# A change to a kernel

A Trainium2 kernel in Tile. Each change is traced through the code before it is run; then its result is given, and at the end why.

## The reference

~~~python
import numpy as np
import jax
import jax.numpy as jnp
def _softmax(x, axis=-1):
    return jax.nn.softmax(x, axis=axis)
def _gelu(x):
    return jax.nn.gelu(x, approximate=True)
def _silu(x):
    return jax.nn.silu(x)
def _sigmoid(x):
    return jax.nn.sigmoid(x)
def _layernorm(x, axis=-1, eps=1e-05):
    m = jnp.mean(x, axis=axis, keepdims=True)
    v = jnp.var(x, axis=axis, keepdims=True)
    return (x - m) / jnp.sqrt(v + eps)
def _scatter_add(tgt, idx, src, axis=0):
    return tgt.at[idx].add(src)
def _segment_sum(src, seg, n):
    return jax.ops.segment_sum(src, seg, n)
kernel_name = 'mk_cond_resid_d1_seqx_r2_f87d8e'
def setup_inputs(seed: int=0):
    np.random.seed(seed)
    _w = jnp.asarray
    def _rec_inputs():
        import jax
        import jax.numpy as jnp
        _rk = jax.random.key(seed)
        x = -7.109e-05 + 0.9999 * jax.random.normal(jax.random.fold_in(_rk, 1), (128, 128, 1024), jnp.float32)
        _lenS = 128 - jax.random.randint(jax.random.fold_in(_rk, 7), (128,), 0, max(1, 128 // 4) + 1, jnp.int32)
        _lenS2 = 128 - jax.random.randint(jax.random.fold_in(_rk, 8), (128,), 0, max(1, 128 // 4) + 1, jnp.int32)
        itok_B_0_7 = jax.random.randint(jax.random.fold_in(_rk, 11), (128,), 0, 8, jnp.int32)
        return (x, itok_B_0_7)
    x, itok_B_0_7 = _rec_inputs()
    def _L0_cond_setup():
        import jax, jax.numpy as jnp
        import numpy as np
        B, C, D, T, N_SUBJECTS = (128, 128, 128, 1024, 8)
        key = jax.random.key(seed)
        kx, ks, kw = jax.random.split(key, 3)
        x = jax.random.normal(kx, (B, C, T), dtype=jnp.float32)
        subjects = jax.random.randint(ks, (B,), 0, N_SUBJECTS, dtype=jnp.int64)
        weights = jax.random.normal(kw, (N_SUBJECTS, C, D), dtype=jnp.float32) * (1.0 / C ** 0.5)
        return {'x': x, 'subjects': subjects, 'weights': weights}
    _L0_cond_all = _L0_cond_setup()
    _L0_cond_in = {k: v for k, v in _L0_cond_all.items() if k in ('weights',)}
    del _L0_cond_all
    return {'x': x, 'itok_B_0_7': itok_B_0_7, 'L0_cond_weights': _L0_cond_in['weights']}
def reference(x, itok_B_0_7, L0_cond_weights):
    import jax
    import jax.numpy as jnp
    def _L0_cond_ref(x, subjects, weights):
        import jax, jax.numpy as jnp
        import numpy as np
        B, C, D, T, N_SUBJECTS = (128, 128, 128, 1024, 8)
        w = weights[subjects]
        out = jnp.einsum('bct,bcd->bdt', x, w)
        return out
    x = x + _L0_cond_ref(x, itok_B_0_7, L0_cond_weights)
    return x
_drawn_inputs = setup_inputs
def setup_inputs(seed=0):
    import zlib
    import numpy as np
    out = dict(_drawn_inputs(seed))
    spreads = {}
    factors = {}
    for name, (base, spread) in spreads.items():
        noise = np.random.default_rng([zlib.crc32(name.encode()), seed]).standard_normal(out[name].shape)
        drawn = base * np.exp(spread * noise) if base else spread * noise
        out[name] = jnp.asarray(drawn.astype(out[name].dtype))
    for name, factor in factors.items():
        out[name] = (out[name] * factor).astype(out[name].dtype)
    return out
~~~

## The kernel

This version passes the check below.

~~~python
from contextlib import ExitStack
import concourse.bass as bass
import concourse.tile as tile
from concourse import mybir
from concourse._compat import with_exitstack
F32 = mybir.dt.float32
I32 = mybir.dt.int32
ALU = mybir.AluOpType
H = 2
P = 2
R = 2
N = 512
IN = 4
OUT = 8
BEHIND = 3
EARLY = 8
LAST = 8
PAIR = 2
WHOLE = 12
DMA = 16
IDLE = 8
ROWS = 4
ALIGN = 4096
QUEUES = {mybir.EngineType.SP: "qSPDynamicHW", mybir.EngineType.Activation: "qActDynamicHW"}
def transfer(nc, engine, out, in_):
    later, nc._always_lower_symbolic_ap = nc._always_lower_symbolic_ap, False
    ins, outs = engine.lower_ap_dma(in_), engine.lower_ap_dma(out)
    nc._always_lower_symbolic_ap = later
    return engine.add_instruction(
        mybir.InstDMACopy(
            name=nc.get_next_instruction_name(),
            engine=engine.engine,
            ins=ins,
            outs=outs,
            mode="Copy",
            cce_op=ALU.bypass,
            queue=QUEUES[engine.engine],
        )
    )
@with_exitstack
def kernel_body(
    ctx: ExitStack,
    tc: tile.TileContext,
    x: bass.AP,
    subjects: bass.AP,
    weights: bass.AP,
    out: bass.AP,
):
    nc = tc.nc
    B, C, T = x.shape
    S, _, D = weights.shape
    A = C // R
    Q = P * H
    NT = B // Q
    SIZE = R * T
    BANKS = SIZE // N
    def sbuf(name, *shape, dtype=F32):
        return ctx.enter_context(nc.sbuf_tensor(name, list(shape), dtype)).ap()
    same = sbuf("same", C, 1, R * D)
    index = sbuf("index", 1, B + 2 * Q, dtype=I32)
    ws = [[sbuf(f"w{u}{p}", C, 1, R * D) for p in range(P)] for u in range(1)]
    room = -(nc.sbuf_base + -nc.sbuf_base % 32) % ALIGN
    if room:
        sbuf("room", C, room // 4)
    x_in = sbuf("x_in", C, IN * P * SIZE)
    x_out = sbuf("x_out", C, OUT * P * SIZE)
    w_all = sbuf("w_all", C, S, R * D)
    ws += [[sbuf(f"w{u}{p}", C, 1, R * D) for p in range(P)] for u in range(1, 2)]
    w_raw = x_out[:A, (OUT * P - 1) * SIZE :]
    zeros = x_out[:, (OUT * P - 2) * SIZE : (OUT * P - 2) * SIZE + N]
    given, near, wrap = (
        x_out[:1, (OUT * P - 3) * SIZE + k * B : (OUT * P - 3) * SIZE + (k + 1) * B].bitcast(I32)
        for k in range(3)
    )
    ps = [
        ctx.enter_context(nc.psum_tensor(f"ps{p}", [C, BANKS, N], F32)).ap() for p in range(P)
    ]
    s_given = tc.alloc_semaphore("s_given")
    s_wall = tc.alloc_semaphore("s_wall")
    s_index = tc.alloc_semaphore("s_index")
    s_zeros = tc.alloc_semaphore("s_zeros")
    s_same = tc.alloc_semaphore("s_same")
    s_sort = tc.alloc_semaphore("s_sort")
    s_product = tc.alloc_semaphore("s_product")
    s_eaten = tc.alloc_semaphore("s_eaten")
    s_added = tc.alloc_semaphore("s_added")
    s_ready = tc.alloc_semaphore("s_ready")
    s_free = tc.alloc_semaphore("s_free")
    s_go = tc.alloc_semaphore("s_go")
    s_room = tc.alloc_semaphore("s_room")
    s_in = [tc.alloc_semaphore(f"s_in{k}") for k in range(IN)]
    s_out = [tc.alloc_semaphore(f"s_out{k}") for k in range(OUT)]
    stores = [(i, 1) for i in range(NT - WHOLE)]
    stores += [(i, PAIR) for i in range(NT - WHOLE, NT, PAIR)]
    stored, counts = {}, [0] * OUT
    for i, n in stores:
        counts[i % OUT] += DMA
        stored[i] = (n, counts[i % OUT])
    def load(i, p):
        at = (i % IN * P + p) * SIZE
        transfer(
            nc,
            nc.scalar,
            x_in[:, at : at + SIZE].rearrange("c (o f) -> c o f", o=1),
            x[i * Q : (i + 1) * Q].rearrange("(h p) (b r) t -> p h b (r t)", p=P, r=ROWS)[p],
        ).then_inc(s_in[i % IN], DMA)
    def store(i, n):
        at = i % OUT * P * SIZE
        return transfer(
            nc,
            nc.sync,
            out[i * Q : (i + n) * Q].rearrange("(g h) (a r) t -> (h a) g (r t)", h=H, r=R),
            x_out[:, at : at + n * P * SIZE].rearrange("a (o f) -> a o f", o=1),
        )
    def subjects_of(at):
        _, subject = nc.values_load_multi_w_load_instructions(
            index[0:1, at],
            engines=[mybir.EngineType.DVE],
            min_val=0,
            max_val=S - 1,
            skip_runtime_bounds_check_because="the index is clamped on the chip above",
        )
        return subject
    def place(u, subject):
        return [
            nc.vector.tensor_tensor(
                ws[u][p][h * A : (h + 1) * A],
                w_all[h * A : (h + 1) * A, bass.ds(subject[h * P + p], 1), :],
                same[h * A : (h + 1) * A],
                ALU.add,
            )
            for p in range(P)
            for h in range(H)
        ]
    def multiply(i):
        nc.tensor.wait_ge(s_go, 1).then_inc(s_go, -1)
        nc.tensor.wait_ge(s_ready, 1).then_inc(s_ready, -1)
        for b in range(BANKS):
            if b % 2 == 0:
                nc.tensor.wait_ge(s_free, 1).then_inc(s_free, -1)
            e, t = divmod(b * N, T)
            for r in range(R):
                for p in range(P):
                    for h in range(H):
                        rows = slice(h * A, (h + 1) * A)
                        at = (i % IN * P + p) * SIZE + r * T + t
                        mm = nc.tensor.matmul(
                            ps[h][p * A : (p + 1) * A, b],
                            ws[i % 2][p][rows, 0, r * D + e * A : r * D + (e + 1) * A],
                            x_in[rows, at : at + N],
                            start=r == 0,
                            stop=r == R - 1,
                        )
            if b % 2 == 1:
                mm.then_inc(s_product, 1)
    def copy(slot, p, half):
        at = slot * (P * SIZE) + (p * SIZE + half * T)
        return nc.vector.tensor_copy(
            x_out[:, bass.ds(at, T)],
            ps[p][:, half * (T // N) : (half + 1) * (T // N)].rearrange("d b n -> d (b n)"),
        )
    def sort(h):
        nc.vector.tensor_copy(
            w_all[h * A : (h + 1) * A].rearrange("c s (r e a) -> c (s r) e a", r=R, e=R),
            w_raw.rearrange("c (g a e) -> c g e a", a=D // R, e=R),
        ).then_inc(s_sort, 1)
    with tc.tile_critical():
        transfer(
            nc,
            nc.scalar,
            w_raw.rearrange("a (s f) -> a s f", s=S),
            weights.rearrange("s (a r) d -> a s (r d)", r=R),
        ).then_inc(s_wall, DMA)
        nc.sync.dma_start(given, subjects.rearrange("(o b) -> o b", o=1)).then_inc(s_given, DMA)
        nc.vector.memset(zeros, 0.0).then_inc(s_zeros, 1)
        nc.tensor.wait_ge(s_zeros, 1)
        for _ in range(IDLE):
            nc.tensor.matmul(ps[P - 1][:, BANKS - 1], zeros[:, :D], zeros, start=True, stop=True)
        nc.vector.memset(index[:, B:], 0).then_inc(s_index, 1)
        nc.gpsimd.wait_ge(s_zeros, 1)
        for h in range(H):
            if h:
                nc.gpsimd.wait_ge(s_same, h)
            nc.gpsimd.affine_select(
                same[:, 0, :],
                same[:, 0, :] if h else zeros[:, : R * D],
                [[2 * C, R], [-2 * C, R], [-1, A]],
                ALU.not_equal,
                1.0,
                base=-h * A,
                channel_multiplier=1,
            ).then_inc(s_same, 1)
        for i in range(NT):
            if i >= IN:
                nc.scalar.wait_ge(s_eaten, i - IN + 1)
            for p in range(P):
                load(i, p)
        nc.vector.wait_ge(s_given, DMA)
        nc.vector.tensor_scalar(near, given, -S, S - 1, ALU.max, ALU.min).then_inc(s_index, 1)
        nc.vector.wait_ge(s_index, 2)
        nc.vector.tensor_scalar(wrap, near, 0, S, ALU.is_lt, ALU.mult).then_inc(s_index, 1)
        nc.vector.wait_ge(s_index, 3)
        nc.vector.tensor_tensor(index[:, :B], near, wrap, ALU.add).then_inc(s_index, 1)
        nc.gpsimd.wait_ge(s_zeros, 1).then_inc(s_room, OUT)
        for i in range(NT):
            if i - OUT in stored:
                n, count = stored[i - OUT]
                nc.gpsimd.wait_ge(s_out[i % OUT], count).then_inc(s_room, n)
            nc.gpsimd.wait_ge(s_in[i % IN], DMA * P * (i // IN + 1)).then_inc(s_ready, 1)
        for i, n in stores[:-1]:
            nc.sync.wait_ge(s_added, i + n + (BEHIND if EARLY <= i < NT - LAST else 0))
            store(i, n).then_inc(s_out[i % OUT], DMA)
        nc.vector.wait_ge(s_index, 4)
        subject = subjects_of(slice(0, 2 * Q))
        nc.vector.wait_ge(s_wall, DMA)
        for h in range(H):
            sort(h)
        nc.vector.wait_ge(s_sort, H)
        nc.vector.wait_ge(s_same, H)
        for u in range(2):
            placed = place(u, subject[u * Q : (u + 1) * Q])
            placed[0].then_inc(s_free, 1)
            placed[-1].then_inc(s_go, 1)
        with nc.vector.Fori(0, NT // 2) as turn:
            for u in range(2):
                subject = subjects_of(bass.ds(turn * (2 * Q) + (u + 2) * Q, Q))
                slot = (turn * 2 + u) % OUT
                nc.vector.wait_ge(s_room, 1).then_inc(s_room, -1)
                for half in range(2):
                    nc.vector.wait_ge(s_product, 1).then_inc(s_product, -1)
                    for p in range(P):
                        copied = copy(slot, p, half)
                        if half and not p:
                            copied.then_inc(s_eaten, 1)
                    copied.then_inc(s_free, 1)
                placed = place(u, subject)
                placed[0].then_inc(s_added, 1)
                placed[-1].then_inc(s_go, 1)
        with nc.tensor.Fori(0, NT // IN):
            for i in range(IN):
                multiply(i)
    with tc.tile_critical() as waits:
        for i, n in stores[:-1]:
            if i >= NT - OUT:
                nc.scalar.wait_ge(s_out[i % OUT], stored[i][1])
    last = store(*stores[-1])
    tc.add_manual_dep(
        last.ins,
        waits.name,
        mybir.DependencyInfo(mybir.DependencyClass.NoSync, mybir.DependencyReason.SCHED_ONLY),
        reason="the end of the program waits for it",
    )
_INS = ["x", "itok_B_0_7", "L0_cond_weights"]
_OUTS = [((128, 128, 1024), "float32")]
def kernel(**inputs):
    import numpy as _np
    import concourse.bacc as _bacc
    import concourse.tile as _tile
    from concourse import mybir as _mybir
    from concourse.bass_utils import run_bass_kernel_spmd as _run
    nc = _bacc.Bacc("TRN2", target_bir_lowering=False, num_devices=1)
    arrays, args = {}, []
    for name in _INS:
        a = _np.ascontiguousarray(inputs[name])
        arrays[f"in_{name}_dram"] = a
        args.append(nc.dram_tensor(f"in_{name}_dram", a.shape, _mybir.dt.from_np(a.dtype), kind="ExternalInput").ap())
    for i, (shape, dtype) in enumerate(_OUTS):
        dt = _mybir.dt.from_np(_np.dtype(dtype))
        args.append(nc.dram_tensor(f"out_{i}_dram", shape, dt, kind="ExternalOutput").ap())
    with _tile.TileContext(nc) as tc:
        kernel_body(tc, *args)
    r = _run(nc, [arrays], core_ids=[0])
    return r.results[0]["out_0_dram"]
~~~

## The check

Each version is built for the chip and then run in the instruction-level simulator with its race detector on. The run must end, and the outputs must be finite and agree with the reference within bounds. A version can fail by a data race, a semaphore race, a deadlock, NaN or inf, wrong values, a read of memory that it has not written, or a refusal by the build. The simulator fills memory that was never written with NaN and refuses most reads of bytes that still belong to an earlier tile. Tile gives a tile its slot at its first write; tiles of one tag take their slots in the order in which the code first writes them, while other ready work may be reordered; a deadlock over slots is found when the kernel is built.

## Change 1, to the kernel above

~~~diff
--- before.py
+++ after.py
@@ -12,14 +12,11 @@
 N = 512
 IN = 4
 OUT = 8
-BEHIND = 3
-EARLY = 8
-LAST = 8
 PAIR = 2
 WHOLE = 12
 DMA = 16
-IDLE = 8
-ROWS = 4
+IDLE = 6
+ROWS = 8
 ALIGN = 4096
 QUEUES = {mybir.EngineType.SP: "qSPDynamicHW", mybir.EngineType.Activation: "qActDynamicHW"}
 def transfer(nc, engine, out, in_):
@@ -57,6 +54,7 @@
     def sbuf(name, *shape, dtype=F32):
         return ctx.enter_context(nc.sbuf_tensor(name, list(shape), dtype)).ap()
     same = sbuf("same", C, 1, R * D)
+    mark = sbuf("mark", 1, 1)
     index = sbuf("index", 1, B + 2 * Q, dtype=I32)
     ws = [[sbuf(f"w{u}{p}", C, 1, R * D) for p in range(P)] for u in range(1)]
     room = -(nc.sbuf_base + -nc.sbuf_base % 32) % ALIGN
@@ -66,7 +64,8 @@
     x_out = sbuf("x_out", C, OUT * P * SIZE)
     w_all = sbuf("w_all", C, S, R * D)
     ws += [[sbuf(f"w{u}{p}", C, 1, R * D) for p in range(P)] for u in range(1, 2)]
-    w_raw = x_out[:A, (OUT * P - 1) * SIZE :]
+    w_raw = x_out[:, (OUT * P - 1) * SIZE : (OUT * P - 1) * SIZE + S * D]
+    pick = x_out[:, (OUT * P - 1) * SIZE + S * D :].rearrange("c (r p) -> c r p", p=C)[:, :R]
     zeros = x_out[:, (OUT * P - 2) * SIZE : (OUT * P - 2) * SIZE + N]
     given, near, wrap = (
         x_out[:1, (OUT * P - 3) * SIZE + k * B : (OUT * P - 3) * SIZE + (k + 1) * B].bitcast(I32)
@@ -80,14 +79,16 @@
     s_index = tc.alloc_semaphore("s_index")
     s_zeros = tc.alloc_semaphore("s_zeros")
     s_same = tc.alloc_semaphore("s_same")
+    s_pick = tc.alloc_semaphore("s_pick")
+    s_picked = tc.alloc_semaphore("s_picked")
     s_sort = tc.alloc_semaphore("s_sort")
-    s_product = tc.alloc_semaphore("s_product")
+    s_ready = tc.alloc_semaphore("s_ready")
+    s_go = tc.alloc_semaphore("s_go")
     s_eaten = tc.alloc_semaphore("s_eaten")
-    s_added = tc.alloc_semaphore("s_added")
-    s_ready = tc.alloc_semaphore("s_ready")
-    s_free = tc.alloc_semaphore("s_free")
-    s_go = tc.alloc_semaphore("s_go")
-    s_room = tc.alloc_semaphore("s_room")
+    s_product, s_added, s_free, s_room = (
+        [tc.alloc_semaphore(f"s_{name}{p}") for p in range(P)]
+        for name in ("product", "added", "free", "room")
+    )
     s_in = [tc.alloc_semaphore(f"s_in{k}") for k in range(IN)]
     s_out = [tc.alloc_semaphore(f"s_out{k}") for k in range(OUT)]
     stores = [(i, 1) for i in range(NT - WHOLE)]
@@ -96,14 +97,17 @@
     for i, n in stores:
         counts[i % OUT] += DMA
         stored[i] = (n, counts[i % OUT])
-    def load(i, p):
-        at = (i % IN * P + p) * SIZE
+    def load(k, p, turn=None):
+        at = (k % IN * P + p) * SIZE
+        first = k * Q + p * H
+        if turn is not None:
+            first = turn * (IN * Q) + first
         transfer(
             nc,
             nc.scalar,
-            x_in[:, at : at + SIZE].rearrange("c (o f) -> c o f", o=1),
-            x[i * Q : (i + 1) * Q].rearrange("(h p) (b r) t -> p h b (r t)", p=P, r=ROWS)[p],
-        ).then_inc(s_in[i % IN], DMA)
+            x_in[:, at : at + SIZE],
+            x[bass.ds(first, H)].rearrange("h (b r) t -> (h b) (r t)", r=ROWS),
+        ).then_inc(s_in[k % IN], DMA)
     def store(i, n):
         at = i % OUT * P * SIZE
         return transfer(
@@ -125,7 +129,7 @@
         return [
             nc.vector.tensor_tensor(
                 ws[u][p][h * A : (h + 1) * A],
-                w_all[h * A : (h + 1) * A, bass.ds(subject[h * P + p], 1), :],
+                w_all[h * A : (h + 1) * A, bass.ds(subject[p * H + h], 1), :],
                 same[h * A : (h + 1) * A],
                 ALU.add,
             )
@@ -136,40 +140,61 @@
         nc.tensor.wait_ge(s_go, 1).then_inc(s_go, -1)
         nc.tensor.wait_ge(s_ready, 1).then_inc(s_ready, -1)
         for b in range(BANKS):
-            if b % 2 == 0:
-                nc.tensor.wait_ge(s_free, 1).then_inc(s_free, -1)
-            e, t = divmod(b * N, T)
+            if b < BANKS // 2:
+                for p in range(P):
+                    nc.tensor.wait_ge(s_free[p], 1 + p).then_inc(s_free[p], -1 - p)
             for r in range(R):
-                for p in range(P):
+                for p in reversed(range(P)):
                     for h in range(H):
+                        bank = b * 2 % BANKS + (b * 2 // BANKS + h) % 2
+                        e, t = divmod(bank * N, T)
                         rows = slice(h * A, (h + 1) * A)
+                        cols = slice((h ^ p) * A, ((h ^ p) + 1) * A)
                         at = (i % IN * P + p) * SIZE + r * T + t
                         mm = nc.tensor.matmul(
-                            ps[h][p * A : (p + 1) * A, b],
+                            ps[p][cols, bank],
                             ws[i % 2][p][rows, 0, r * D + e * A : r * D + (e + 1) * A],
                             x_in[rows, at : at + N],
                             start=r == 0,
                             stop=r == R - 1,
                         )
-            if b % 2 == 1:
-                mm.then_inc(s_product, 1)
-    def copy(slot, p, half):
-        at = slot * (P * SIZE) + (p * SIZE + half * T)
+                        if r == R - 1 and b >= BANKS // 2:
+                            mm.then_inc(s_product[p], 1)
+    def half_of(slot, half):
+        at = slot * (P * SIZE) + half * T
+        banks = slice(half * (T // N), (half + 1) * (T // N))
+        return at, banks
+    def copy(slot, half):
+        at, banks = half_of(slot, half)
         return nc.vector.tensor_copy(
-            x_out[:, bass.ds(at, T)],
-            ps[p][:, half * (T // N) : (half + 1) * (T // N)].rearrange("d b n -> d (b n)"),
-        )
-    def sort(h):
-        nc.vector.tensor_copy(
-            w_all[h * A : (h + 1) * A].rearrange("c s (r e a) -> c (s r) e a", r=R, e=R),
-            w_raw.rearrange("c (g a e) -> c g e a", a=D // R, e=R),
+            x_out[:, bass.ds(at, T)], ps[0][:, banks].rearrange("d b n -> d (b n)")
+        )
+    def swap(slot, half, h):
+        at, banks = half_of(slot, half)
+        return nc.scalar.copy(
+            x_out[h * A : (h + 1) * A, bass.ds(at + SIZE, T)],
+            ps[1][(1 - h) * A : (2 - h) * A, banks].rearrange("d b n -> d (b n)"),
+        )
+    def sort(engine, r):
+        engine(
+            w_all.rearrange("c s (r e a) -> c r s e a", r=R, e=R)[:, r],
+            ps[0][:, r * R : (r + 1) * R].rearrange("c g (s a e) -> c (g s) e a", a=A, e=R),
         ).then_inc(s_sort, 1)
+    def take(i):
+        slot = i % OUT if isinstance(i, int) else i
+        nc.scalar.wait_ge(s_room[1], 1).then_inc(s_room[1], -1)
+        for half in range(2):
+            nc.scalar.wait_ge(s_product[1], H).then_inc(s_product[1], -H)
+            for h in range(H):
+                swap(slot, half, h).then_inc(s_free[1], 1)
+        nc.scalar.copy(mark, mark).then_inc(s_added[1], 1)
     with tc.tile_critical():
+        load(0, 0)
         transfer(
             nc,
             nc.scalar,
-            w_raw.rearrange("a (s f) -> a s f", s=S),
-            weights.rearrange("s (a r) d -> a s (r d)", r=R),
+            w_raw.rearrange("c (s d) -> c s d", s=S),
+            weights.rearrange("s c d -> c s d"),
         ).then_inc(s_wall, DMA)
         nc.sync.dma_start(given, subjects.rearrange("(o b) -> o b", o=1)).then_inc(s_given, DMA)
         nc.vector.memset(zeros, 0.0).then_inc(s_zeros, 1)
@@ -178,6 +203,15 @@
             nc.tensor.matmul(ps[P - 1][:, BANKS - 1], zeros[:, :D], zeros, start=True, stop=True)
         nc.vector.memset(index[:, B:], 0).then_inc(s_index, 1)
         nc.gpsimd.wait_ge(s_zeros, 1)
+        nc.gpsimd.affine_select(
+            pick.rearrange("c r (h b) -> c r h b", h=H),
+            zeros[:, : R * C].rearrange("c (r h b) -> c r h b", r=R, h=H),
+            [[-1, R], [0, H], [-R, A]],
+            ALU.not_equal,
+            1.0,
+            base=0,
+            channel_multiplier=1,
+        ).then_inc(s_pick, 1)
         for h in range(H):
             if h:
                 nc.gpsimd.wait_ge(s_same, h)
@@ -190,51 +224,71 @@
                 base=-h * A,
                 channel_multiplier=1,
             ).then_inc(s_same, 1)
-        for i in range(NT):
-            if i >= IN:
-                nc.scalar.wait_ge(s_eaten, i - IN + 1)
+        for p in range(P):
+            nc.gpsimd.wait_ge(s_same, H).then_inc(s_room[p], OUT)
+        for k in range(IN):
             for p in range(P):
-                load(i, p)
+                if (k, p) != (0, 0):
+                    load(k, p)
+        nc.tensor.wait_ge(s_pick, 1)
+        nc.tensor.wait_ge(s_wall, DMA)
+        for r in range(R):
+            for g in range(S * D // N):
+                nc.tensor.matmul(
+                    ps[0][:, r * R + g],
+                    pick[:, r],
+                    w_raw[:, g * N : (g + 1) * N],
+                    start=True,
+                    stop=True,
+                ).then_inc(s_picked, 1)
+        nc.scalar.wait_ge(s_picked, S * D // N * R)
+        sort(nc.scalar.copy, 1)
+        with nc.scalar.Fori(0, NT // IN - 1) as turn:
+            for k in range(IN):
+                take((turn * IN + k) % OUT)
+                nc.scalar.wait_ge(s_eaten, 1).then_inc(s_eaten, -1)
+                for p in range(P):
+                    load(IN + k, p, turn)
+        for i in range(NT - IN, NT):
+            take(i)
         nc.vector.wait_ge(s_given, DMA)
         nc.vector.tensor_scalar(near, given, -S, S - 1, ALU.max, ALU.min).then_inc(s_index, 1)
         nc.vector.wait_ge(s_index, 2)
         nc.vector.tensor_scalar(wrap, near, 0, S, ALU.is_lt, ALU.mult).then_inc(s_index, 1)
         nc.vector.wait_ge(s_index, 3)
         nc.vector.tensor_tensor(index[:, :B], near, wrap, ALU.add).then_inc(s_index, 1)
-        nc.gpsimd.wait_ge(s_zeros, 1).then_inc(s_room, OUT)
         for i in range(NT):
             if i - OUT in stored:
                 n, count = stored[i - OUT]
-                nc.gpsimd.wait_ge(s_out[i % OUT], count).then_inc(s_room, n)
+                for p in range(P):
+                    nc.gpsimd.wait_ge(s_out[i % OUT], count).then_inc(s_room[p], n)
             nc.gpsimd.wait_ge(s_in[i % IN], DMA * P * (i // IN + 1)).then_inc(s_ready, 1)
         for i, n in stores[:-1]:
-            nc.sync.wait_ge(s_added, i + n + (BEHIND if EARLY <= i < NT - LAST else 0))
+            for p in range(P):
+                nc.sync.wait_ge(s_added[p], i + n)
             store(i, n).then_inc(s_out[i % OUT], DMA)
         nc.vector.wait_ge(s_index, 4)
         subject = subjects_of(slice(0, 2 * Q))
-        nc.vector.wait_ge(s_wall, DMA)
-        for h in range(H):
-            sort(h)
-        nc.vector.wait_ge(s_sort, H)
+        nc.vector.wait_ge(s_picked, S * D // N * R)
+        sort(nc.vector.tensor_copy, 0)
+        nc.vector.wait_ge(s_sort, R)
         nc.vector.wait_ge(s_same, H)
         for u in range(2):
             placed = place(u, subject[u * Q : (u + 1) * Q])
-            placed[0].then_inc(s_free, 1)
+            placed[0].then_inc(s_free[0], 1)
+            placed[1].then_inc(s_free[1], 2)
             placed[-1].then_inc(s_go, 1)
         with nc.vector.Fori(0, NT // 2) as turn:
             for u in range(2):
                 subject = subjects_of(bass.ds(turn * (2 * Q) + (u + 2) * Q, Q))
                 slot = (turn * 2 + u) % OUT
-                nc.vector.wait_ge(s_room, 1).then_inc(s_room, -1)
+                nc.vector.wait_ge(s_room[0], 1).then_inc(s_room[0], -1)
                 for half in range(2):
-                    nc.vector.wait_ge(s_product, 1).then_inc(s_product, -1)
-                    for p in range(P):
-                        copied = copy(slot, p, half)
-                        if half and not p:
-                            copied.then_inc(s_eaten, 1)
-                    copied.then_inc(s_free, 1)
+                    nc.vector.wait_ge(s_product[0], H).then_inc(s_product[0], -H)
+                    copied = copy(slot, half).then_inc(s_free[0], 1)
                 placed = place(u, subject)
-                placed[0].then_inc(s_added, 1)
+                placed[0].then_inc(s_added[0], 1)
+                placed[1].then_inc(s_eaten, 1)
                 placed[-1].then_inc(s_go, 1)
         with nc.tensor.Fori(0, NT // IN):
             for i in range(IN):
~~~

### Trace

**1. Hunks in order.**
- Constants: `BEHIND`, `EARLY`, `LAST` go; `IDLE` 6, `ROWS` 8.
- New `mark` [1,1]. `w_raw` becomes 128 partitions × 1024 columns of `x_out` slot 7; `pick` follows it.
- New `s_pick`, `s_picked`; `s_product`, `s_added`, `s_free`, `s_room` become one per `p`.
- `load`: batch `k*Q + p*H + h`, symbolic `turn`. `place`: `subject[p*H+h]`.
- `multiply`: new bank formula, `ps[p][cols, bank]`, new waits and increments.
- `copy` reads `ps[0]` on VectorE; `swap` reads `ps[1]` on ScalarE; `sort` reads `ps[0]`; `take` ends in `nc.scalar.copy(mark, mark)`.
- Prologue: `pick` on GpSimd, four pick matmuls, `s_room[p]` seeded after `s_same`, `sort` split over two engines, ScalarE `Fori`.
- Stores wait on both `s_added[p]`; the VectorE loop signals `s_eaten` from `placed[1]`.

**2. Constants.** A=64, Q=4, NT=32, SIZE=2048, BANKS=4. Each `ps[p]` is 4 banks, 8 in all. `x_in` 64 KiB, `x_out` 128 KiB, `w_all` 8 KiB; `mark` falls before the `room` padding, so growth is small.

**3. Layouts.** `load(k,p)` fills partition h·64+a with rows 2a, 2a+1 of batch 4k+2p+h: the DRAM side is 32 runs of 8·1024 elements, the same flat order as 128×2048. `store` with `(g h)` puts batch 2g+h at columns g·SIZE, partitions h·64+a, which matches g=p. `subject[p*H+h]` matches too. For tile 31: turn 6, k=3, `first` = 96+28+2p = 124, 126, inside B=128.

`pick`: the pattern value is c − r − 2b, equal to zero at c=2b+r, so `pick[c,r,(h b)]` is 1 there. The matmul gives `ps[0][(h b), r*2+g]` = `weights[s, 2b+r, d]`, with s=4g..4g+3. `sort` splits d as `(a e)`, d=2a+e, into `w_all[c,s,(r e a)]`. That is the layout `multiply` slices at `r*D + e*A`. `pick` occupies columns 30720+1024 to +1280, inside the 32768 of `x_out`, written by `affine_select` before `wait_ge(s_pick, 1)`.

**4. Banks in `multiply`.** b=0: h0→0, h1→1. b=1: h0→2, h1→3. b=2: h0→1, h1→0. b=3: h0→3, h1→2. Each (h, bank) pair occurs once with r=0 `start`, r=1 `stop`. Do two row tiles write one bank together? Within one b the two h use different banks. Across b, bank 0 is written by h0 at b=0 and h1 at b=2, on `cols` 0:64 and 64:128, different quadrants, so neither zero region clears the other. For p=1, h lands on partitions (1−h)·64, and `swap` reads `(1-h)*A` into `h*A`. Banks 0,1 hold e=0 and form half 0, complete after b=2.

**5. `s_product`, `s_free`.** At b=2, r=1, each p gets two increments; b=3 gives two more. Readers wait for H=2 and subtract 2. The Trainium skill, page "TensorE: Matmul & The Clock Gate", states that matmuls start and end in program order, so the first 2 means half 0 is done. While half 0 is copied, b=3 writes banks 2,3 only. `s_free[0]`: seeded 1+1, spent 1 at b=0 and b=1 of tile 0; then two copies give 2 per tile. `s_free[1]`: seeded 2+2, spent 2+2; four swaps give 4 per tile. Tile i+1, b=0 writes banks 0,1 after the half-0 copy and the two half-0 swaps. The counts balance up to tile 31.

The seeds come after `wait_ge(s_sort, R)`, so tile 0 overwrites `ps[0]` only after both sorts. The two sorts read banks 0,1 (VectorE) and 2,3 (ScalarE): disjoint.

**6. `x_out` scratch against slots 6 and 7.** `w_raw` and `pick` sit in slot 7, p=1, first overwritten by `swap` at tile 7, after `s_picked` on ScalarE. `zeros` (slot 7, p=0) is overwritten by VectorE at tile 7, after `s_room[0]`, seeded behind `s_same` = 2, and after products that follow the idle matmuls. `given/near/wrap` (columns 26624 on, slot 6, p=1) are overwritten by ScalarE at tile 6, which depends through `s_product[1]`, `s_go` on VectorE past `wait_ge(s_index, 4)`. All three are ordered.

**7. `s_eaten`, `s_in`, `s_room`.** ScalarE, tile i (0..27): `take(i)`, wait `s_eaten`, load tile i+4 into slot i%4. `placed[1]` of tile i follows VectorE's wait on half 1 of `s_product[0]`; with `reversed(range(P))` the p=0 matmuls are last, so every read of `x_in` slot i%4 and of `ws[u]` has ended. `s_in[0]` receives 32 from `load(0,0)` and `load(0,1)`; GpSimd waits for 32·(i//4+1), the full count. Circular wait? GpSimd at i=8 waits for store 0, which needs `s_added[p]` ≥ 1 from tile 0, whose `s_ready` was given at i=0. At i=28, `stored[20]` has n=2 and frees slots 4,5; room totals 8+20+2+2=32 per p. No cycle appears.

**8. `mark`: who writes it first?** It is declared `mark = sbuf("mark", 1, 1)`, a tensor of its own, placed between `same` and `index`. Its only other occurrence is

`nc.scalar.copy(mark, mark).then_inc(s_added[1], 1)`

Is there an earlier write? The memsets cover `zeros` and `index[:, B:]`. The `affine_select`s write `pick` and `same[:, 0, :]`. The DMAs write `x_in`, `w_raw`, `given`. None names `mark`, and `same` and `index` are separate allocations. So at the end of `take(0)` (turn 0, k=0) ScalarE reads four bytes that nothing wrote, and copies the NaN fill back onto them. The value feeds no output. The access itself is a read of never-written memory, on every schedule.

**9. Neighbours of that copy.** It follows the half-1 swaps on ScalarE with no wait, and its increment stands for them toward `nc.sync.wait_ge(s_added[p], i + n)`. The Trainium skill, page "PSUM — Partial Sum Buffer", gives the ScalarE queue as strict FIFO but does not say that completion follows that order. This is a possible race between swap and store 0, and it arises only after the copy in step 8 has run. The copy of tile 1 reads what the copy of tile 0 wrote, with four swaps between; later again.

**10. New operands at build.** `swap` reads PSUM from partition 64 and writes SBUF from 0, both quadrant starts, fp32; the Trainium skill does not say whether ScalarE operands may start on different partitions. The symbolic `bass.ds(first, H)` goes through `transfer`, whose lowering code is not printed. Both stay open as a smaller risk of refusal.

**11. Weighing.** Layouts, banks and semaphore counts close. A build refusal (step 10) would come first but rests on nothing printed. The unwritten read of `mark` in `take(0)` is certain and precedes the possible store race of step 9. It could be reported as NaN on the way, or go unflagged since it reaches no output; the likeliest report is the read of unwritten memory at `nc.scalar.copy(mark, mark)`.

Verdict before the run: it reads memory that it has not written, or goes out of bounds (chance of passing: 10 in 100).

### Result

The version read memory that it had not written, or went out of bounds.

~~~text
RuntimeError: Attempt to read data for sbuf tensor mark (id: 7) accessed memory that's uninitialized
~~~

## Trying a fix

Step 8 of the trace found this: the message's `sbuf tensor mark (id: 7)` is the one-element `mark`, read by `nc.scalar.copy(mark, mark)` in `take`. A repair can supply an initialised source; `same` already is one, ordered before every `take`.

~~~diff
--- before.py
+++ after.py
@@ -188,5 +188,5 @@
             for h in range(H):
                 swap(slot, half, h).then_inc(s_free[1], 1)
-        nc.scalar.copy(mark, mark).then_inc(s_added[1], 1)
+        nc.scalar.copy(mark, same[:1, 0, :1]).then_inc(s_added[1], 1)
     with tc.tile_critical():
         load(0, 0)
~~~

`take` first waits on `s_room[1]`, seeded only after `s_same` reached H, so `same[:1, 0, :1]` is written, and nothing rewrites it. `mark` is now only written, which also drops the read of the previous tile's copy. No space or semaphore count changes. Left over are unordered rewrites of `mark` within ScalarE, the increment standing for earlier swaps, and later faults that the first one hid. Passing is more likely than not. Chance of passing: 77 in 100.

The patched version failed with a data race.

~~~text
RaceCondition: Single-core race (core 0)
WRITE(mark) without proper synchronization with prior op WRITE(mark) which is Activation instruction #15, but this WRITE is only synchronized with Activation instructions through #14.
Prior Instruction I-109 : ACT TensorCopy out=[dt.float32@mark_set:[[1, 1], [1, 1]]] in=[dt.float32@same_set:[[256, 1], [1, 1]]]  update:S[s_added1]++1
Current Instruction I-134 : ACT TensorCopy out=[dt.float32@mark_set:[[1, 1], [1, 1]]] in=[dt.float32@same_set:[[256, 1], [1, 1]]]  update:S[s_added1]++1
~~~

### A second try, on top of the first

The first fault is gone: the printed `in` is `same`, and the unwritten read no longer stops the run. Another fault that it hid now shows. I-109 and I-134 are both the copy at the end of `take`, both write the single element of `mark`, and both increment `s_added[1]`. The message's #14 and #15 belong to the prior side: #15 is the earlier copy, and the later one is synchronized only through #14, likely the last swap before it, whose `s_free[1]` increment comes back through TensorE's products. Nothing that ScalarE waits on that early follows the `s_added[1]` increment. The chain store, `s_out`, GpSimd, `s_room[1]` does, and it returns `OUT` tiles later. A repair can give each slot its own element of `mark`, as `x_out` has, so that a rewrite comes only after that chain.

~~~diff
--- before.py
+++ after.py
@@ -55,5 +55,5 @@
         return ctx.enter_context(nc.sbuf_tensor(name, list(shape), dtype)).ap()
     same = sbuf("same", C, 1, R * D)
-    mark = sbuf("mark", 1, 1)
+    mark = sbuf("mark", 1, OUT)
     index = sbuf("index", 1, B + 2 * Q, dtype=I32)
     ws = [[sbuf(f"w{u}{p}", C, 1, R * D) for p in range(P)] for u in range(1)]
@@ -188,5 +188,5 @@
             for h in range(H):
                 swap(slot, half, h).then_inc(s_free[1], 1)
-        nc.scalar.copy(mark, same[:1, 0, :1]).then_inc(s_added[1], 1)
+        nc.scalar.copy(mark[:, bass.ds(slot, 1)], same[:1, 0, :1]).then_inc(s_added[1], 1)
     with tc.tile_critical():
         load(0, 0)
~~~

Tile 8 rewrites column 0 only after a ninth unit of `s_room[1]`, which follows store 0 and thus the copy of tile 0. For the pairs, tile 29 follows store 20, which waited for 22 copies. `mark` grows to 32 bytes, ahead of the `room` padding. New risks are one more dynamic offset on ScalarE and faults in later tiles or the tail. The same `slot` already addresses the swaps, so passing is likely. Chance of passing: 82 in 100.

The patched version passed the check.

The run confirms that both messages are gone with the two edits together; the patched version was not run on a chip. Reading `same` cures the unwritten read, and one column per slot lets the existing `s_room[1]` chain order each rewrite of `mark` without a new wait. Nothing of the change is given up except 28 more bytes for `mark`. The column edit was not run alone.

## Why change 1 failed

The deciding rule for the first fault is the checker's, as the message gives it: a copy's read of unwritten SBUF is refused even if the value is unused. Before the change no dummy copy existed: `placed[0].then_inc(s_added, 1)` put the increment on a VectorE add whose operands were written and waited for.

The second fault falls under another rule of the checker: two ScalarE writes of the same bytes need synchronization between them, and following each other in the ScalarE queue did not count. TensorE is treated otherwise: the idle matmuls rewrite one bank with no wait between them, and that version passes. The swaps never met it, since each tile writes its own slot of `x_out` and a slot comes round again only after its store has returned room. The single element of `mark` was rewritten every tile, outside that protection; indexed by `slot`, it falls under it.

By the code, only the checker objects to either fault: the copy exists to carry the `s_added[1]` increment, and `mark` feeds no other instruction and no output. No chip run of either version is shown.

The trace in hindsight. Step 8 decided it and holds, except for one clause: the NaN fill was not copied back onto `mark`, since the run stopped at the read.

Step 9 looked at the copies of tiles 0 and 1 but named only the read between them. The first try removed that read, and the run then stopped at the write after write between the same two copies.

The results settle step 10: the version built, with the cross-partition `swap` and the symbolic `bass.ds(first, H)`, and the patched version keeps both. Step 11's alternatives, a NaN report or no flag, fall to the first message.

In the patched version the copy still follows the half-1 swaps with no wait, and its increment releases the store. The race detector accepted it; that settles nothing about the chip.

To carry over. When a change adds a dummy instruction only to carry a semaphore increment, find the writer of its source operand and the wait that orders it; a self-copy of a freshly declared tensor is an unwritten read on its first execution. Then check its destination: if it is written again, the second write has to be ordered after the first, and for this check ScalarE's queue order is not enough; a wait or an existing chain of waits does it.
